# A change to a kernel

A Trainium2 kernel in raw Bass for eight cores. Each change is traced through the code before it is run; then its result is given, and at the end why.

## The inputs

From the reference program:

~~~python
kernel_name = 'mk_prb_d1_jaxref_1024_9348d3'
~~~

The reference program's inputs, by name, type and shape, before any split over the cores:

~~~text
L0_attn_h_t: float32 [8, 2048, 1024]
L0_attn_W_DQ: float32 [1024, 32]
L0_attn_b_DQ: float32 [32]
L0_attn_W_UQ: float32 [32, 1024]
L0_attn_b_UQ: float32 [1024]
L0_attn_W_DKV: float32 [1024, 32]
L0_attn_b_DKV: float32 [32]
L0_attn_W_UK: float32 [32, 1024]
L0_attn_b_UK: float32 [1024]
L0_attn_W_UV: float32 [32, 1024]
L0_attn_b_UV: float32 [1024]
L0_attn_W_QR: float32 [32, 256]
L0_attn_b_QR: float32 [256]
L0_attn_W_KR: float32 [1024, 32]
L0_attn_b_KR: float32 [32]
L0_attn_W_O: float32 [1024, 1024]
L0_attn_b_O: float32 [1024]
L0_ffn_router_w: float32 [8, 1024]
L0_ffn_router_b: float32 [8]
L0_ffn_temperature: float32 [1]
L0_ffn_wg: float32 [8, 1024, 2048]
L0_ffn_wp: float32 [8, 1024, 2048]
L0_ffn_wo: float32 [8, 2048, 1024]
~~~

## The kernel

This version passes the check below. Parts that the changes do not touch are left out, as marked.

~~~python
import math
import contextlib
import numpy as np
import ml_dtypes
import concourse.bass as bass
import concourse.mybir as mybir
F32 = mybir.dt.float32
BF16 = mybir.dt.bfloat16
F16 = mybir.dt.float16
I32 = mybir.dt.int32
AF = mybir.ActivationFunctionType
ALU = mybir.AluOpType
AX = mybir.AxisListType
D = 1024
DC = 32
DHR = 32
H = 8
DK = 128
E = 8
FF = 2048
EPS = 1e-5
SC = 1.0 / math.sqrt(DK + DHR)
CAP = 544
TC = 512
REG = 2048
ZMAX = 1e25
NW = 12
KB, KR, KT, KE, KV, KP, KI, KO, KD, KW = 0, 1, 9, 10, 34, 50, 51, 179, 307, 339
KF = KW + 768
BF = ml_dtypes.bfloat16
XSLOTS = 16
SEM_NAMES = (["qc", "qk", "qwo", "qc2", "xw", "sc", "as"]
             + ["x%d" % i for i in range(XSLOTS)]
             + ["ys%d" % i for i in range(8)] + ["xs%d" % i for i in range(5)] + ["al%d" % i for i in range(4)] + ["yg%d" % i for i in range(5)]
             + ["w%d" % i for i in range(NW)]
             + ["t_pre", "t_tr", "t_pj", "t_tm", "t_q", "t_s", "t_pv", "t_uz", "t_gt", "t_wp",
                "t_x", "t_r", "t_hr", "s_rr", "v_rr", "v_hr", "t_g", "t_p", "t_o", "t_wf", "t_y",
                "v_pre", "v_st", "v_nm", "v_tr", "v_tm", "v_q", "v_uz", "v_rz", "v_un", "v_g", "v_t",
                "v_h", "v_x", "v_ea", "v_y", "v_pc", "v_zf", "v_wc", "v_ob", "v_ls", "p_mv", "p_wm", "v_tk", "s_tr", "v_fl", "v_fl2", "t_zf",
                "s_sd", "s_xn", "p_xn", "s_q", "s_pj", "s_ex", "s_g", "s_relu", "s_uz", "v_er", "v_yb", "t_cb", "v_wl", "s_rs", "p_r"]
             + ["r_z", "r_x", "r_xn", "r_sc", "r_sl", "r_xs", "r_w", "r_wo", "r_tx", "r_vx", "r_tg", "r_tp", "r_sr", "r_vh",
                "r_to", "r_so", "r_st", "r_tq", "r_vq", "r_ts", "r_vm", "r_se", "r_te", "r_ve", "r_tu", "r_vz",
                "r_vu", "r_tn", "r_vn", "r_ty", "r_g", "r_pr", "r_vc", "r_vy", "r_y"])
GPOS = {-1: [("T1", 0)], 1: [("B1", 0)], 2: [("C", 0), ("PJ", 2)], 5: [("C", 1), ("PJ", 3)], 8: [("C", 2)], 15: [("RK", 0)], 22: [("LS", 0)]}
GSLOT = {("T1", 0): (0,), ("B1", 0): (0,), ("C", 0): (0,)}
def gate_steps(n):
    return GPOS.get(n, [])
V_TILES = [8, 10, 12, 13, 14, 15]
P_TILES = [3, 6, 9, 12, 14]
TOK_BANK = (3, 4, 3, 3)
def normed(i):
    np_ = len([x for x in P_TILES if x <= i])
    return np_, i + 1 - np_
def copied(i):
    nv = len([x for x in V_TILES if x <= i])
    return nv, i + 1 - nv
UNIT_OF = {_e: _e + 1 for _e in range(7)}
K1 = 1
QPOS = 12
XFRONT = {15: (0, 1), 16: (2, 3, 4)}
LWFT = 5
JORD = (0, 4, 1, 2, 3)
XAT = ((0,), (1,), (2, 3), (4,), ())
GFT = ((1, 2, 3, 4, 5), (10, 11, 12, 13, 14))
YB = {3: 0, 4: 1, 5: 2, 7: 3}
WE = 2
WFT = (9, 10, 11)
CFT = 12
YFT = (5, 6)
def key_tiles(e):
    if e not in UNIT_OF:
        return []
    return list(range(K1 if e == 0 else 0, 16))
def next_unit(e):
    return UNIT_OF.get(e + 1)
def projected(e, ft):
    if e not in YB or ft not in YFT:
        return []
    i = 4 * YB[e] + 2 * YFT.index(ft)
    return [i, i + 1]
def plan():
    where, before, last, order = {}, {}, {}, [0, 1, 2, 3]
    def use(u, allowed):
        k = [x for x in order if x in allowed][0]
        order.remove(k)
        order.append(k)
        where[u], before[u], last[k] = k, last.get(k), u
    use(("Q", 0), (2,))
    use(("S", 0), (2,))
    for g in gate_steps(-1):
        use(g, GSLOT[g])
    for n in range(16 + K1):
        if n % 16 == 0:
            use(("U", n // 16), (3,))
        for n2 in (2 * n, 2 * n + 1):
            if n2 >= 1:
                use(("S", n2), (0, 1, 2))
            for g in gate_steps(n2):
                use(g, GSLOT.get(g, (0, 1, 2)))
        if n == QPOS:
            use(("Q", 1), (0, 1, 2))
        for j in XFRONT.get(n, ()):
            use(("X", 0, j), (0, 1, 2))
    for e in range(E):
        u = UNIT_OF.get(e)
        kts = key_tiles(e)
        if u is not None and e >= 1:
            use(("U", u), (3,))
        for ft in range(16):
            g, p = ("G", e, ft), ("P", e, ft)
            use(p, (0, 1, 2))
            where[g], before[g] = where[p], before[p]
            if before[p] is not None and before[p][0] == "P":
                before[g] = ("G",) + before[p][1:]
            if ft < len(kts):
                for p in range(2):
                    use(("S", 32 * u + 2 * kts[ft] + p), (0, 1, 2))
            if ft % 8 == 7:
                use(("R", e, ft // 8), (0, 1, 2))
            if e == WE and ft in WFT:
                use(("W", WFT.index(ft)), (0, 1, 2))
            if e == WE and ft == CFT:
                use(("CB", 0), (0, 1, 2))
            if e == 0 and ft == LWFT:
                use(("LW", 0), (0, 1, 2))
            for i in projected(e, ft):
                use(("Y", i), (0, 1, 2))
        for q in range(5):
            use(("O", e, q), [k for k in (0, 1, 2) if q != 1 or k != where[("O", e, 0)]])
            if q == 0:
                use(("H", e), (0, 1, 2))
            if q == 2 and next_unit(e) is not None:
                use(("Q", next_unit(e)), (0, 1, 2))
            if e + 1 < E:
                for j in XAT[q]:
                    use(("X", e + 1, j), [k for k in ((0, 1, 2, 3) if q >= 2 else (0, 1, 2)) if k != where[("O", e, q)]])
    return where, before
def freed(use):
    k, i = use[0], use[1]
    if k == "Q":
        return ("v_q", i) if i >= 1 else ("s_q", 1)
    if k == "S":
        return "s_ex", i + 1
    if k == "U":
        return ("v_uz", 2 * i) if i >= 1 else ("s_uz", 2)
    if k == "T1":
        return "v_g", 6
    if k == "B1":
        return "v_g", 8
    if k == "C":
        return "v_g", 11 + 6 * i
    if k == "PJ":
        return "s_pj", 2 * i + 2
    if k == "RK":
        return "v_t", 20
    if k == "LS":
        return "v_ls", 3
    if k == "LW":
        return "v_wl", 1
    if k == "W":
        return "v_pre", (7, 8, 10)[i]
    if k == "CB":
        return "v_pre", 11
    if k == "Y":
        return "v_y", i + 1
    if k == "X":
        return "v_x", 5 * i + use[2] + 1
    if k == "R":
        return "v_rr", 2 * i + use[2] + 1
    if k == "H":
        return "v_hr", i + 1
    if k == "G":
        return "s_relu", 16 * i + use[2] + 1
    if k == "P":
        return "v_h", 16 * i + use[2] + 1
    if JORD[use[2]] == 4:
        return "v_er", 2 * i + 1
    return "v_ea", 5 * i + use[2] + 1
def build_nc(T):
    NT = T // 128
    NB = T // 512
    WHERE, BEFORE = plan()
    nc = bass.Bass("TRN2", target_bir_lowering=False)
    dx = nc.dram_tensor("x", [T, D], F32, kind="ExternalInput").ap()
    dy = nc.dram_tensor("y", [T, D], F32, kind="ExternalOutput").ap()
    dw = {}
    for nm, shp in [("wo_attn", [H * DK, D]), ("wg", [E, D, FF]), ("wp", [E, D, FF]), ("wexp", [E, FF, D]),
                    ("pw", [33, 4 * D]), ("pq", [33, H * DHR]), ("bo", [D]), ("pk", [128, KF])]:
        dw[nm] = nc.dram_tensor(nm, shp, F32, kind="ExternalInput").ap()
    dw["pb"] = nc.dram_tensor("pb", [128, 512], BF16, kind="ExternalInput").ap()
    dxn = nc.dram_tensor("xn_rows", [T, D // 2], I32, kind="Internal").ap()
    dxs2 = nc.dram_tensor("xs_all", [E * REG, D], BF16, kind="Internal").ap()
    dor2 = nc.dram_tensor("out_all", [E * REG, D], F32, kind="Internal").ap()
    with contextlib.ExitStack() as stack:
        en = stack.enter_context
        S = {}
        for nm, shp, dt in [
            ("cb", [128, 512], BF16), ("cf", [128, KW], F32), ("tok", [128, NT, 1], F32), ("io", [128, 5], F16), ("rb16", [128, 2 * NT], F16),
            ("wcat", [128, 8, 104], BF16),
# ... lines 200 to 213 left out
        ]:
            S[nm] = en(nc.sbuf_tensor("s_" + nm, shp, dt)).ap()
        pb = en(nc.psum_tensor("psum8", [128, 4096], F32)).ap()
        pbf = pb.bitcast(BF16)
        m = {s: en(nc.semaphore("sem_" + s)) for s in SEM_NAMES}
# ... lines 219 to 237 left out
        WO = S["yg"].rearrange("p a b -> p (a b)").bitcast(BF16).rearrange("p (c d) -> p c d", d=D)
# ... lines 239 to 273 left out
        def bank(b, w=512):
            return pb[:, b * 512: b * 512 + w]
        def bankb(b, w=1024):
            return pbf[:, b * 1024: b * 1024 + w]
        def slot(k):
            return pb[:, k * 1024:(k + 1) * 1024]
        @block.sync
        def _(q):
            def load_x(i):
                q.dma_start(out=xin[:, i % XSLOTS, :], in_=dx[i * 128:(i + 1) * 128, :]).then_inc(m["x%d" % (i % XSLOTS)], 16)
# ... lines 284 to 291 left out
            def store_y(i):
                q.wait_ge(m["p_r"], i + 1)
                q.dma_start(out=dy[i * 128:(i + 1) * 128, :], in_=xin[:, i, :]).then_inc(m["ys%d" % (i // 2)], 16)
            def store_xn(i):
                np_, ns = normed(i)
                if i in P_TILES:
                    q.wait_ge(m["p_xn"], np_)
                else:
                    q.wait_ge(m["s_xn"], ns)
                q.dma_start(out=dxn[i * 128:(i + 1) * 128, :], in_=xn[:, i, :].bitcast(I32)).then_inc(m["xw"], 16)
# ... lines 302 to 410 left out
            def rows_of_y(i):
                np_, ns = normed(i)
                if i in P_TILES:
                    g.wait_ge(m["p_xn"], np_)
                else:
                    g.wait_ge(m["s_xn"], ns)
                g.tensor_scalar(xin[:, i, :], xin[:, i, :], S["rsd"][:, i, 1:2], S["nmr"][:, i:i + 1],
                                ALU.mult, ALU.add).then_inc(m["p_r"], 1)
# ... lines 419 to 515 left out
        def _(t):
            def keep_busy(n, b):
                for _ in range(n):
                    t.matmul(bank(b), warm[:, 0:128], warm[:, 128:640], start=True, stop=True)
# ... lines 520 to 534 left out
            def prep_g():
                t.wait_ge(m["v_pre"], 5)
                for h in range(H):
                    mm = t.matmul(pb[64:97, 4 * 512 + h * 34:4 * 512 + h * 34 + 33], wuqT[:, h, 0:33],
                                  wukT[:, h, 0:33], start=True, stop=True)
                mm.then_inc(m["t_pre"], 1)
            def copied_tile(j):
                nv, ns = copied(j)
                if j in V_TILES:
                    t.wait_ge(m["v_tr"], nv)
                else:
                    t.wait_ge(m["s_tr"], ns)
            def token_major(j):
                B = j // 4
# ... lines 549 to 601 left out
            def take_q0():
                t.wait_ge(m["v_tm"], 4)
                q_proj(0)
            def scores(u, kt, p):
                n2 = 2 * (16 * u + kt) + p
                k = take(("S", n2))
                if kt == 0 and p == 0:
                    if u == 0:
                        t.wait_ge(m["s_q"], 1)
                    else:
                        t.wait_ge(m["v_q"], u)
                if u == 0 and kt % 4 == 0 and p == 0:
                    t.wait_ge(m["s_pj"], 2 * (kt // 4) + 2)
                for c in range(4):
                    o = kt * 128 + 32 * c
                    t.matmul(bank(2 * k)[32 * c:32 * c + 32, :], S["P96"][0:64, o:o + 32], S["qt"][0:64, u % 2, p, :],
                             start=True, stop=True)
                    mm = t.matmul(bank(2 * k + 1)[32 * c:32 * c + 32, :], S["kk2"][64:128, o:o + 32],
                                  S["qt"][64:128, u % 2, p, :], start=True, stop=True)
                mm.then_inc(m["t_s"], 1)
# ... lines 622 to 653 left out
            token_major(NT - 1)
            def values(u, kt):
                n = 16 * u + kt
                t.wait_ge(m["s_ex"], 2 * n + 2)
                if kt == 0:
                    take(("U", u))
                    if u == 0:
                        t.wait_ge(m["v_tm"], 2 * NB)
                for b, w in ((6, S["ckt"][:, kt, :]), (7, S["onesb"][:, 0:32])):
                    for j in range(4):
                        mm = t.matmul(pb[32 * j:32 * j + 32, b * 512:(b + 1) * 512], w,
                                      S["Eb"][:, (2 * n + j // 2) % 4, (j % 2) * 512:(j % 2 + 1) * 512],
                                      start=(kt == 0), stop=(kt == 15))
                mm.then_inc(m["t_pv"], 1)
            def out_proj(i):
                k = take(("Y", i))
                t.wait_ge(m["v_un"], 2 * (i // 4) + 2)
                for dh in range(2):
                    for gg in range(2):
                        mm = t.matmul(bank(2 * k + dh), S["un"][:, gg, i * 128:(i + 1) * 128],
                                      S["wpr"][:, gg, dh * 512:(dh + 1) * 512], start=(gg == 0), stop=(gg == 1))
                mm.then_inc(m["t_y"], 1)
            def bias_everywhere():
                k = take(("CB", 0))
                t.wait_ge(m["v_pre"], 10)
                for dh in range(2):
                    mm = t.matmul(bank(2 * k + dh), S["onesb"][32 * dh:32 * dh + 1, :], S["c0"][32 * dh:32 * dh + 1, :],
                                  start=True, stop=True)
                mm.then_inc(m["t_cb"], 1)
            def bias_rows(b, sem):
                for dh in range(2):
                    mm = t.matmul(bank(b + dh), S["onesb"][32 * dh:32 * dh + 1, :], S["c0"][32 * dh:32 * dh + 1, :],
                                  start=False, stop=True)
                mm.then_inc(m[sem], 1)
            def out_weights(i):
# ... lines 689 to 700 left out
                mm.then_inc(m["t_wp"], 1)
            def gating(n2):
                for nm, it in gate_steps(n2):
                    if nm == "T1":
                        k = take((nm, it))
# ... lines 706 to 717 left out
                        t.wait_ge(m["v_g"], 10 + 6 * it)
                        t.matmul(pb[:, k * 1024:k * 1024 + 8], S["onesf"], cs[:, 2, :],
                                 start=True, stop=True).then_inc(m["t_gt"], 1)
                    if nm == "PJ":
                        project(it, 2 * take((nm, it)))
                    if nm == "RK":
                        k = take((nm, it))
                        t.wait_ge(m["v_t"], 15)
                        o = k * 1024
                        t.matmul(pb[:, o:o + 128], S["ltri"], S["selb"], start=True, stop=False)
                        for sh in range(1, NT):
                            t.matmul(pb[:, o + 8 * sh:o + 128], S["onesb"], S["selb"][:, 0:128 - 8 * sh],
                                     start=False, stop=(sh == NT - 1))
                        t.wait_ge(m["v_t"], 17)
                        t.matmul(pb[:, o + 512:o + 520], S["onesb"], S["cnt"], start=True, stop=True
                                 ).then_inc(m["t_gt"], 1)
                    if nm == "LS":
                        k = take((nm, it))
                        for j in range(2 * NT):
                            if j == 0:
                                t.wait_ge(m["v_ob"], 2)
                            if j == NT:
                                t.wait_ge(m["v_ob"], 3)
                            mm = t.matmul(pb[:, k * 1024:k * 1024 + 40], obh[:, :, j], obv[:, j, :],
                                          start=(j == 0), stop=(j == 2 * NT - 1))
                        mm.then_inc(m["t_gt"], 1)
            def weight_lists():
                k = take(("LW", 0))
                t.wait_ge(m["v_pc"], 12)
                for j in range(2 * NT):
                    mm = t.matmul(pb[:, k * 1024:k * 1024 + 120], obh[:, :, j], obw[:, j, :],
                                  start=(j == 0), stop=(j == 2 * NT - 1))
                mm.then_inc(m["t_gt"], 1)
            def x_tile(e, j):
                k = take(("X", e, j))
                t.wait_ge(m["xs%d" % j], 16 * (e + 1))
                r = 128 if j < 4 else 32
                for c in range(8):
                    mm = t.transpose(bankb(2 * k)[:, c * 128:c * 128 + r], xsb[0:r, j, c:D:8], S["eyeb"][0:r, 0:r])
                mm.then_inc(m["t_x"], 1)
            gating(-1)
            for n in range(16 + K1):
                for p in range(2):
                    if n or p:
                        scores(n // 16, n % 16, p)
                    gating(2 * n + p)
                if n == QPOS:
                    q_proj(1)
                for j in XFRONT.get(n, ()):
                    x_tile(0, j)
                if n > 0:
                    values((n - 1) // 16, (n - 1) % 16)
            values(1, K1 - 1)
            def up(e, ft, i, nm, sem):
                k = take((nm, e, ft))
                for c in range(8):
                    wi = 4 * (ft // 8) + 2 * i + c // 4
                    if ft % 8 == 0 and c % 4 == 0:
                        t.wait_ge(m["w%d" % wi], 16 * (e + 1))
                    wt = ring[:, wi, :].rearrange("p (c f) -> p c f", c=4)
                    mm = t.matmul(bank(2 * k + i), wt[:, c % 4, (ft % 8) * 128:(ft % 8 + 1) * 128], S["xT"][:, c, 0:TC],
                                  start=(c == 0), stop=(c == 7))
                mm.then_inc(m[sem], 1)
            def up_rest(e, hf):
                k = take(("R", e, hf))
                for c in range(8):
                    for g4 in range(4):
                        wt = ring[:, 4 * hf + 2 * (g4 // 2) + c // 4, :].rearrange("p (c f) -> p c f", c=4)
                        mm = t.matmul(pb[32 * g4:32 * g4 + 32, 2 * k * 512:(2 * k + 1) * 512], S["xT"][:, c, TC:CAP],
                                      wt[:, c % 4, (g4 % 2) * 512:(g4 % 2 + 1) * 512], start=(c == 0), stop=(c == 7))
                mm.then_inc(m["t_r"], 1)
            def hidden_rest(e):
                k = take(("H", e))
                t.wait_ge(m["v_rr"], 2 * e + 2)
                for b in range(4):
                    mm = t.transpose(bankb(2 * k)[:, b * 128:(b + 1) * 128], S["hr"][:, b * 128:(b + 1) * 128], S["eyeb"])
                mm.then_inc(m["t_hr"], 1)
            def down(e, q):
                k = take(("O", e, q))
                j = JORD[q]
                for f in range(16):
                    if q == 0:
                        if f % 4 == 0:
                            t.wait_ge(m["w%d" % (8 + f // 4)], 16 * (e + 1))
                        t.wait_ge(m["v_h"], 16 * e + f + 1)
                        if f == 8:
                            hidden_rest(e)
                    wt = ring[:, 8 + f // 4, :].rearrange("p (f d) -> p f d", f=4)
                    for dh in range(2):
                        mm = t.matmul(pb[:, (2 * k + dh) * 512:(2 * k + dh + 1) * 512],
                                      hT[:, f, j * 128:(j + 1) * 128], wt[:, f % 4, dh * 512:(dh + 1) * 512],
                                      start=(f == 0), stop=(f == 15))
                    if q == 4 and f % 4 == 3 and f < 15:
                        mm.then_inc(m["t_wf"], 1)
                mm.then_inc(m["t_o"], 1)
            def down_last(e, q):
                k = take(("O", e, q))
                j = JORD[q]
                for dh in range(2):
                    for f in range(16):
                        wt = ring[:, 8 + f // 4, :].rearrange("p (f d) -> p f d", f=4)
                        mm = t.matmul(pb[:, (2 * k + dh) * 512:(2 * k + dh + 1) * 512],
                                      hT[:, f, j * 128:(j + 1) * 128], wt[:, f % 4, dh * 512:(dh + 1) * 512],
                                      start=(f == 0), stop=(f == 15))
                    mm.then_inc(m["t_o"], 1)
            def down_rest(e, q):
                k = take(("O", e, q))
                t.wait_ge(m["v_hr"], e + 1)
                for f4 in range(4):
                    wt = ring[:, 8 + f4, :].rearrange("p (f d) -> p f d", f=4)
                    for dh in range(2):
                        for g4 in range(4):
                            mm = t.matmul(pb[32 * g4:32 * g4 + 32, (2 * k + dh) * 512:(2 * k + dh + 1) * 512],
                                          hT[:, 4 * f4 + g4, 512:544], wt[:, g4, dh * 512:(dh + 1) * 512],
                                          start=(f4 == 0), stop=(f4 == 3))
                mm.then_inc(m["t_o"], 1)
            def range_flag():
                t.wait_ge(m["v_zf"], 3)
                t.wait_ge(m["v_uz"], 14)
                t.matmul(bank(6)[0:1, 0:1], cs[:, 0, 3:4], S["onesf"][:, 0:1], start=True, stop=True).then_inc(m["t_zf"], 1)
            for e in range(E):
                u = UNIT_OF.get(e)
                kts = key_tiles(e)
                t.wait_ge(m["v_x"], 5 * (e + 1))
                for ft in range(16):
                    up(e, ft, 0, "G", "t_g")
                    up(e, ft, 1, "P", "t_p")
                    if ft < len(kts):
                        scores(u, kts[ft], 0)
                        scores(u, kts[ft], 1)
                    if 0 < ft <= len(kts):
                        values(u, kts[ft - 1])
                    if ft % 8 == 7:
                        up_rest(e, ft // 8)
                    if ft == 15 and len(kts) == 16:
                        values(u, 15)
                    if e == WE and ft in WFT:
                        out_weights(WFT.index(ft))
                    if e == WE and ft == CFT:
                        bias_everywhere()
                    if e == 0 and ft == LWFT:
                        weight_lists()
                    for i in projected(e, ft):
                        out_proj(i)
                for q in range(5):
                    if JORD[q] == 4:
                        down_rest(e, q)
                    elif 5 * e + q == 5 * E - 1:
                        down_last(e, q)
                    else:
                        down(e, q)
                    if q == 2 and next_unit(e) is not None:
                        q_proj(next_unit(e))
                    if e + 1 < E:
                        for j in XAT[q]:
                            x_tile(e + 1, j)
                    elif q == 0:
                        range_flag()
            t.wait_ge(m["v_fl"], 1)
            bad = t.value_load(S["fl"][0:1, 1:2])
            with t.If(bad > 0):
                for b in range(E * 4):
                    t.wait_ge(m["r_xs"], 16 * (b + 1))
                    if b >= 1:
                        t.wait_ge(m["r_so"], 4 * b)
                    for j in range(4):
                        for c in range(8):
                            mm = t.transpose(bankb(j)[:, c * 128:(c + 1) * 128], rxs[:, j, c:D:8], S["eyeb"])
                    mm.then_inc(m["r_tx"], 1)
                    t.wait_ge(m["r_vx"], b + 1)
                    for ft in range(16):
                        n = 16 * b + ft
                        if n >= 1:
                            t.wait_ge(m["r_vh"], n)
                        if ft % 4 == 0:
                            t.wait_ge(m["r_w"], 16 * (8 * b + 2 * (ft // 4) + 2))
                        for i, sem in ((0, "r_tg"), (1, "r_tp")):
                            wt = rwc[:, i, :].rearrange("p (c f) -> p c f", c=8)
                            for c in range(8):
                                mm = t.matmul(bank(i), wt[:, c, (ft % 4) * 128:(ft % 4 + 1) * 128], S["xT"][:, c, 0:512],
                                              start=(c == 0), stop=(c == 7))
                            mm.then_inc(m[sem], 1)
                    t.wait_ge(m["r_vh"], 16 * (b + 1))
                    t.wait_ge(m["r_wo"], 16 * 4 * (b + 1))
                    for j in range(4):
                        n = 4 * b + j
                        if n >= 1:
                            t.wait_ge(m["r_so"], n)
                        for f in range(16):
                            wt = rwc[:, 2 + f // 4, :].rearrange("p (f d) -> p f d", f=4)
                            for dh in range(2):
                                mm = t.matmul(bank(2 + dh), hT[:, f, j * 128:(j + 1) * 128],
                                              wt[:, f % 4, dh * 512:(dh + 1) * 512], start=(f == 0), stop=(f == 15))
                        mm.then_inc(m["r_to"], 1)
                for i in range(NT):
                    for h in range(H):
                        n = H * i + h
                        if n >= 1:
                            t.wait_ge(m["r_vu"], n)
                        if n == 0:
                            t.wait_ge(m["r_so"], 16 * E)
                        qs = S["P96"][64:97, i * 128:(i + 1) * 128]
                        t.matmul(pb[0:64, 4 * 512:4 * 512 + 128], S["Gt"][64:97, h, :], qs, start=True, stop=True)
                        t.matmul(pb[0:1, 5 * 512:5 * 512 + 128], S["gcst"][64:97, h:h + 1], qs, start=True, stop=True
                                 ).then_inc(m["r_tq"], 1)
                        t.wait_ge(m["r_vq"], 2 * n + 2)
                        for k in range(4):
                            t.matmul(bank(k), rqs[0:64, :], S["P96"][0:64, k * 512:(k + 1) * 512], start=True, stop=False)
                            mm = t.matmul(bank(k), rcs[0:1, :], rrl[0:1, :], start=False, stop=True)
                        mm.then_inc(m["r_ts"], 1)
                        t.wait_ge(m["r_se"], n + 1)
                        for k in range(NT):
                            mm = t.transpose(bankb(4 + k // 8)[:, (k % 8) * 128:(k % 8 + 1) * 128],
                                             rE[:, k * 128:(k + 1) * 128], S["eyeb"])
                        mm.then_inc(m["r_te"], 1)
                        t.wait_ge(m["r_ve"], n + 1)
                        for k in range(NT):
                            mm = t.matmul(bank(6, 32), rET[:, k, :], S["ckt"][:, k, :], start=(k == 0), stop=(k == NT - 1))
                        mm.then_inc(m["r_tu"], 1)
                    t.wait_ge(m["r_vu"], H * (i + 1))
                    for gg in range(2):
                        mm = t.transpose(bankb(7)[:, gg * 128:(gg + 1) * 128], run[:, gg * 128:(gg + 1) * 128], S["eyeb"])
                    mm.then_inc(m["r_tn"], 1)
                    t.wait_ge(m["r_vn"], i + 1)
                    for dh in range(2):
                        for gg in range(2):
                            t.matmul(bank(4 + dh), S["un"][:, gg, i * 128:(i + 1) * 128],
                                     S["wpr"][:, gg, dh * 512:(dh + 1) * 512], start=(gg == 0), stop=False)
                    bias_rows(4, "r_ty")
                    t.wait_ge(m["r_vy"], i + 1)
        @block.vector
        def _(v):
            v.memset(S["epsc"], EPS).then_inc(m["v_pre"], 1)
            v.memset(S["P96"][96:97, :], 1.0).then_inc(m["v_pre"], 1)
            def joint_weights():
                v.wait_ge(m["qc2"], 2 * 16)
                for k in range(3):
                    v.tensor_copy(S["wcat"][:, :, 8 + 32 * k:40 + 32 * k], wst[:, k, :].rearrange("p (c w) -> p c w", c=8)
                                  ).then_inc(m["v_wc"], 1)
            def prep_evac():
                v.wait_ge(m["t_pre"], 2)
                v.tensor_copy(S["wcat"][:, :, 0:8], bankb(4)[:, 0:64].rearrange("p (c e) -> p c e", c=8)
                              ).then_inc(m["v_pre"], 1)
                v.tensor_copy(wuqT[:, :, 0:33], bankb(4)[:, 64:336].rearrange("p (h c) -> p h c", h=8)[:, :, 0:33]
                              ).then_inc(m["v_pre"], 1)
                v.wait_ge(m["t_pre"], 3)
                v.tensor_copy(wukT[:, :, 0:33], bankb(5)[:, 0:272].rearrange("p (h c) -> p h c", h=8)[:, :, 0:33])
                v.tensor_copy(wuvT[:, :, 0:33], bankb(5)[:, 272:544].rearrange("p (h c) -> p h c", h=8)[:, :, 0:33]
                              ).then_inc(m["v_pre"], 1)
            def prep_g():
                v.wait_ge(m["t_pre"], 4)
                gps = pb[64:97, 4 * 512:4 * 512 + 272].rearrange("p (h c) -> p h c", h=8)
                v.tensor_copy(S["Gt"][64:97, :, 0:32], gps[:, :, 0:32])
                v.tensor_copy(S["gcst"][64:97, :], gps[:, :, 32:33].squeeze(2)).then_inc(m["v_pre"], 1)
            tp = S["tmpB"]
            def temperature():
                v.tensor_scalar_max(tp[:, 1:2], S["cf"][:, KT:KT + 1], 0.1).then_inc(m["v_t"], 1)
                v.wait_ge(m["v_t"], 1)
                v.reciprocal(tp[:, 2:3], tp[:, 1:2]).then_inc(m["v_t"], 1)
                v.wait_ge(m["v_t"], 2)
                v.tensor_scalar(S["rbB"], S["cf"][:, KR:KR + 8], tp[:, 2:3], None, ALU.mult).then_inc(m["v_t"], 1)
                v.tensor_scalar(S["tok"].squeeze(2), S["cf"][:, KV:KV + NT], 128.0, S["cf"][:, KP:KP + 1], ALU.mult, ALU.add
                                ).then_inc(m["v_tk"], 1)
                v.tensor_copy(S["io"], iob[:, 0:5]).then_inc(m["v_tk"], 1)
            def stats(i):
                v.wait_ge(m["x%d" % i], 16)
                for k in range(2):
                    v.bn_stats(S["bst"][:, i % 4, 6 * k:6 * k + 6], xin[:, i, k * 512:(k + 1) * 512]
                               ).then_inc(m["v_st"], 1)
            def inverse_deviation(i):
                v.wait_ge(m["s_sd"], i + 1)
                v.reciprocal(S["rsd"][:, i, 0:1], S["rsd"][:, i, 1:2]).then_inc(m["v_nm"], 1)
            def mean_and_variance(i):
                v.wait_ge(m["v_st"], 3 * i + 2)
                v.bn_aggr(S["mv"][:, i, :], S["bst"][:, i % 4, :]).then_inc(m["v_st"], 1)
            def shift_and_scale(i):
                v.wait_ge(m["v_nm"], 2 * i + 1)
                v.tensor_scalar_add(S["rsd"][:, i, 1:2], S["rsd"][:, i, 0:1], 1.0)
                v.tensor_scalar(S["nmr"][:, i:i + 1], S["mv"][:, i, 0:1], S["rsd"][:, i, 0:1], -1.0, ALU.mult, ALU.mult
                                ).then_inc(m["v_nm"], 1)
            def evac_x(i):
                v.wait_ge(m["t_tr"], i + 1)
                B, j = i // 4, i % 4
                if B >= 2:
                    v.wait_ge(m["t_pj"], B - 1)
                o = (0, 1, 6, 7)[i % 4]
                v.tensor_copy(xbk[B % 2][:, :, j * 128:(j + 1) * 128], bankb(o).rearrange("p (c t) -> p c t", c=8)
                              ).then_inc(m["v_tr"], 1)
            def evac_tm(B):
                v.wait_ge(m["t_tm"], B + 1)
                tm = pb[:, TOK_BANK[B] * 512:TOK_BANK[B] * 512 + 160].rearrange("p (j c) -> p j c", j=4)
                v.scalar_tensor_tensor(lav[:, 4 * B:4 * B + 4, :], tm[:, :, 0:8], tp[:, 2:3],
                                       S["rbB"].unsqueeze(1).broadcast_to([128, 4, 8]), ALU.mult, ALU.add).then_inc(m["v_tm"], 1)
                v.tensor_tensor(S["ckt"][:, 4 * B:4 * B + 4, :], tm[:, :, 8:40],
                                S["cf"][:, KD:KD + 32].unsqueeze(1).broadcast_to([128, 4, 32]), ALU.add).then_inc(m["v_tm"], 1)
# ... lines 1013 to 1035 left out
            def b8(a):
                return a.broadcast_to([128, NT, 8])
            def over_tiles(a):
                return a.unsqueeze(1).broadcast_to([128, NT, 8])
# ... lines 1040 to 1077 left out
                def after():
                    v.wait_ge(m["v_t"], n[0])
                def done(ins):
                    ins.then_inc(m["v_t"], 1)
                    n[0] += 1
# ... lines 1083 to 1161 left out
            def lists_of(k):
                o = k * 1024
                v.wait_ge(m["t_gt"], 7)
                v.tensor_scalar(S["lst"], pb[:, o:o + 40], -1.0, 0.0, ALU.add, ALU.max).then_inc(m["v_ls"], 1)
            def scatter_lists(k):
                o = k * 1024
                v.tensor_scalar(S["lz"], pb[:, o:o + 40], 0.0, float(2 * T), ALU.is_equal, ALU.mult).then_inc(m["v_ls"], 1)
                v.wait_ge(m["v_ls"], 2)
                v.scalar_tensor_tensor(S["lsts"], pb[:, o:o + 40], -1.0, S["lz"], ALU.add, ALU.add).then_inc(m["v_ls"], 1)
# ... lines 1171 to 1181 left out
            def spread_pieces():
                pc = S["pc"]
                v.wait_ge(m["v_pc"], 6)
                for p in range(3):
                    v.tensor_tensor(opc[p], S["oh"].rearrange("p k (i e) -> p (k i) e", e=8),
                                    pc[:, p, :].unsqueeze(2).broadcast_to([128, 2 * NT, 8]), ALU.mult).then_inc(m["v_pc"], 1)
            def piece_columns(p):
                v.wait_ge(m["v_pc"], 7 + p)
                v.tensor_tensor(obw[:, :, 40 * p:40 * p + 40].rearrange("p j (e a) -> p j e a", a=5),
                                opc[p].unsqueeze(3).broadcast_to([128, 2 * NT, 8, 5]),
                                oa.unsqueeze(2).broadcast_to([128, 2 * NT, 8, 5]), ALU.mult).then_inc(m["v_pc"], 1)
            def slot_weights(k):
                v.wait_ge(m["t_gt"], 8)
                v.tensor_reduce(S["wl"], pb[:, k * 1024:k * 1024 + 120].rearrange("p (q c) -> p c q", q=3), axis=AX.X,
                                op=ALU.add).then_inc(m["v_wl"], 1)
                v.wait_ge(m["v_wl"], 1)
                v.tensor_scalar(S["wl"], S["wl"], 1.0 / 32768.0, None, ALU.mult).then_inc(m["v_wl"], 1)
            def evac_q(u, k):
                v.wait_ge(m["t_q"], u + 1)
                v.tensor_copy(S["qt"][:, u % 2, :, :].rearrange("p a b -> p (a b)"), slot(k)).then_inc(m["v_q"], 1)
            def copy_unit(u):
                v.wait_ge(m["t_pv"], 16 * (u + 1))
                v.wait_ge(m["v_un"], u)
                v.wait_ge(m["v_rz"], 2 * u)
                v.tensor_copy(S["ucp"], bank(6)).then_inc(m["v_uz"], 1)
                v.tensor_copy(S["zcp"], bank(7)).then_inc(m["v_uz"], 1)
            def invert_sums(u):
                if u >= 1:
                    v.wait_ge(m["v_uz"], 2 * u)
                else:
                    v.wait_ge(m["s_uz"], 2)
                v.reciprocal(S["rz"], S["zcp"]).then_inc(m["v_rz"], 1)
            def normalize_unit(u):
                qb, gg = u // 2, u % 2
                v.wait_ge(m["v_rz"], 2 * u + 1)
                v.tensor_tensor(S["un"][:, gg, qb * 512:(qb + 1) * 512], S["ucp"], S["rz"], ALU.mult
                                ).then_inc(m["v_un"], 1)
                v.reduce_max(S["zst"][:, u:u + 1], S["zcp"], axis=AX.X)
                v.tensor_reduce(S["zst"][:, 8 + u:9 + u], S["zcp"], axis=AX.X, op=ALU.min).then_inc(m["v_rz"], 1)
# ... lines 1221 to 1248 left out
            def add_projection(i):
                v.wait_ge(m["v_pre"], 11)
                v.wait_ge(m["al%d" % (i % 4)], 16 * (i // 4 + 1))
                v.tensor_tensor(yg[i % 4], yg[i % 4], c0b, ALU.add).then_inc(m["v_yb"], 1)
                v.wait_ge(m["v_yb"], i + 1)
                v.wait_ge(m["t_y"], i + 1)
                v.tensor_tensor(yg[i % 4], yg[i % 4], slot(WHERE[("Y", i)]), ALU.add).then_inc(m["v_y"], 1)
# ... lines 1256 to 1272 left out
            def evac_rows(e, j):
                k = WHERE[("X", e, j)]
                r = 128 if j < 4 else 32
                v.wait_ge(m["t_x"], 5 * e + j + 1)
                v.tensor_copy(S["xT"][:, :, j * 128:j * 128 + r], bankb(2 * k).rearrange("p (c t) -> p c t", c=8)[:, :, 0:r]
                              ).then_inc(m["v_x"], 1)
            def range_sums():
                v.reduce_max(cs[:, 0, 0:1], S["zst"][:, 0:8], axis=AX.X).then_inc(m["v_zf"], 1)
                v.tensor_reduce(cs[:, 0, 1:2], S["zst"][:, 8:16], axis=AX.X, op=ALU.min).then_inc(m["v_zf"], 1)
                v.wait_ge(m["v_zf"], 2)
                v.tensor_scalar(cs[:, 0, 0:1], cs[:, 0, 0:1], ZMAX, None, ALU.is_gt)
                v.tensor_scalar(cs[:, 0, 2:3], cs[:, 0, 1:2], 1.0 / ZMAX, None, ALU.is_lt).then_inc(m["v_fl2"], 1)
                v.wait_ge(m["v_fl2"], 1)
                v.tensor_tensor(cs[:, 0, 3:4], cs[:, 0, 0:1], cs[:, 0, 2:3], ALU.add).then_inc(m["v_zf"], 1)
            def set_flag():
                v.tensor_scalar(gs[0:1, 0, 6:7], gs[0:1, 0, 7:8], float(CAP), None, ALU.is_gt).then_inc(m["v_fl2"], 1)
                v.wait_ge(m["t_zf"], 1)
                v.wait_ge(m["v_fl2"], 2)
                v.tensor_tensor(gs[0:1, 0, 5:6], gs[0:1, 0, 6:7], bank(6)[0:1, 0:1], ALU.add).then_inc(m["v_fl2"], 1)
                v.wait_ge(m["v_fl2"], 3)
                v.tensor_scalar(S["fl"][0:1, 1:2], gs[0:1, 0, 5:6], 1.0, None, ALU.min).then_inc(m["v_fl"], 1)
            def rest_product(e, hf):
                o = WHERE[("R", e, hf)] * 1024
                hr = S["hr"][64 * hf:64 * hf + 64, :]
                v.wait_ge(m["s_rr"], 2 * e + hf + 1)
                v.tensor_tensor(hr, hr, pb[64:128, o:o + 512], ALU.mult).then_inc(m["v_rr"], 1)
            def hidden_rest(e):
                v.wait_ge(m["t_hr"], e + 1)
                v.tensor_copy(hT[:, :, TC:CAP].rearrange("p (b k) t -> p k b t", k=4),
                              bankb(2 * WHERE[("H", e)], 512).rearrange("p (k b t) -> p k b t", k=4, b=4)
                              ).then_inc(m["v_hr"], 1)
            for j in range(5):
                evac_rows(0, j)
            for e in range(E):
                for ft in range(16):
# ... lines 1308 to 1325 left out
                    if e == 0 and ft == 8:
                        normalize_unit(0)
                    if e == WE and ft in WFT:
                        weights(WFT.index(ft))
                    if e == WE and ft == CFT:
                        v.wait_ge(m["t_cb"], 1)
                        v.tensor_copy(c0b, slot(WHERE[("CB", 0)])).then_inc(m["v_pre"], 1)
                    for i in projected(e, ft):
                        add_projection(i)
                    if e + 1 == E and ft == 10:
                        range_sums()
                hidden_rest(e)
                for q in range(5):
                    add_expert(e, q)
                    if q == 2 and next_unit(e) is not None:
                        evac_q(next_unit(e), WHERE[("Q", next_unit(e))])
                    if e + 1 < E:
                        for j in XAT[q]:
                            evac_rows(e + 1, j)
                    elif q == 0:
                        set_flag()
                    if q == 0 and e in UNIT_OF:
                        copy_unit(UNIT_OF[e])
                    if q == 2 and e in UNIT_OF:
                        invert_sums(UNIT_OF[e])
                        normalize_unit(UNIT_OF[e])
            v.wait_ge(m["v_fl"], 1)
            bad = v.value_load(S["fl"][0:1, 1:2])
            with v.If(bad > 0):
                v.wait_ge(m["sc"], 80 * E - 16)
                n = 5 * (E - 1) + JORD[4]
                v.tensor_scalar(S["lsts"][:, n:n + 1], S["lsts"][:, n:n + 1], 0, T, ALU.mult, ALU.add
                                ).then_inc(m["r_sl"], 1)
                v.memset(rzr, 0.0).then_inc(m["r_sl"], 1)
                v.memset(rrl, 1.0).then_inc(m["r_sl"], 1)
                v.tensor_tensor(gk, S["rk"].rearrange("p (i e) -> p i e", e=8),
                                S["ec"][:, 2:3, :].broadcast_to([128, NT, 8]), ALU.add).then_inc(m["r_sl"], 1)
                v.wait_ge(m["r_sl"], 4)
                v.tensor_tensor(gexv, oh1, gk, ALU.mult).then_inc(m["r_sl"], 1)
                v.tensor_tensor(lav, oh2, gk, ALU.mult).then_inc(m["r_sl"], 1)
                v.wait_ge(m["r_sl"], 6)
                v.reduce_sum(gs[:, :, 0:1], gexv, axis=AX.X).then_inc(m["r_sl"], 1)
                v.reduce_sum(gs[:, :, 1:2], lav, axis=AX.X).then_inc(m["r_sl"], 1)
                v.wait_ge(m["r_sl"], 8)
                v.tensor_copy(rsl.rearrange("p k i -> p i k"), gs[:, :, 0:2]).then_inc(m["r_sl"], 1)
                for b in range(E * 4):
                    v.wait_ge(m["r_tx"], b + 1)
                    for j in range(4):
                        ins = v.tensor_copy(S["xT"][:, :, j * 128:(j + 1) * 128], bankb(j).rearrange("p (c t) -> p c t", c=8))
                    ins.then_inc(m["r_vx"], 1)
                    for ft in range(16):
                        n = 16 * b + ft
                        v.wait_ge(m["r_sr"], n + 1)
                        v.wait_ge(m["r_tp"], n + 1)
                        v.tensor_tensor(hT[:, ft, 0:512], S["rl"][:, 0, 0:512], bank(1), ALU.mult).then_inc(m["r_vh"], 1)
                for i in range(NT):
                    for h in range(H):
                        n = H * i + h
                        v.wait_ge(m["r_tq"], n + 1)
                        v.tensor_copy(rqs[0:64, :], pb[0:64, 4 * 512:4 * 512 + 128]).then_inc(m["r_vq"], 1)
                        v.tensor_copy(rcs[0:1, :], pb[0:1, 5 * 512:5 * 512 + 128]).then_inc(m["r_vq"], 1)
                        v.wait_ge(m["r_ts"], n + 1)
                        v.reduce_max(rst[:, 0:1], pb[:, 0:T], axis=AX.X).then_inc(m["r_vz"], 1)
                        v.wait_ge(m["r_vz"], 2 * n + 1)
                        v.tensor_scalar(rst[:, 1:2], rst[:, 0:1], -SC, None, ALU.mult).then_inc(m["r_vm"], 1)
                        v.wait_ge(m["r_te"], n + 1)
                        v.tensor_copy(rET.rearrange("p k q -> p (k q)"), pbf[:, 4 * 1024:6 * 1024]).then_inc(m["r_ve"], 1)
                        v.reciprocal(rst[:, 3:4], rst[:, 2:3]).then_inc(m["r_vz"], 1)
                        v.wait_ge(m["r_tu"], n + 1)
                        v.wait_ge(m["r_vz"], 2 * n + 2)
                        if h == 0 and i >= 1:
                            v.wait_ge(m["r_tn"], i)
                        v.tensor_scalar(run[:, h * 32:(h + 1) * 32], bank(6, 32), rst[:, 3:4], None, ALU.mult
                                        ).then_inc(m["r_vu"], 1)
                    v.wait_ge(m["r_tn"], i + 1)
                    v.tensor_copy(S["un"][:, :, i * 128:(i + 1) * 128], bankb(7)[:, 0:256].rearrange("p (k q) -> p k q", k=2)
                                  ).then_inc(m["r_vn"], 1)
                    v.wait_ge(m["r_pr"], i + 1)
                    v.wait_ge(m["r_g"], 32 * (i + 1))
                    xt = rgx[:, 0, :]
                    for k in range(2):
                        if k == 1:
                            v.wait_ge(m["r_vc"], 2 * i + 1)
                        v.scalar_tensor_tensor(xt, rgg[:, k, :], S["w12"][:, k, i:i + 1], xt, ALU.mult, ALU.add
                                               ).then_inc(m["r_vc"], 1)
                    v.wait_ge(m["r_vc"], 2 * i + 2)
                    v.wait_ge(m["r_ty"], i + 1)
                    v.tensor_tensor(xt, xt, pb[:, 4 * 512:6 * 512], ALU.add).then_inc(m["r_vy"], 1)
        @block.scalar
        def _(s):
            def evac_pj(B):
                if B == 0:
                    s.wait_ge(m["qc2"], 2 * 16)
                b = 2 if B < 2 else 2 * WHERE[("PJ", B)]
                s.wait_ge(m["t_pj"], B + 1)
                s.activation(out=S["P96"][0:96, B * 512:(B + 1) * 512], in_=pb[0:96, b * 512:(b + 1) * 512],
                             func=AF.Identity, bias=S["bcat"]).then_inc(m["s_pj"], 1)
                s.activation(out=S["kk2"][64:128, B * 512:(B + 1) * 512], in_=pb[0:64, b * 512:(b + 1) * 512],
                             func=AF.Identity, bias=S["bcat"][0:64, :]).then_inc(m["s_pj"], 1)
            def evac_x(i):
                s.wait_ge(m["t_tr"], i + 1)
                B, j = i // 4, i % 4
                if B >= 2:
                    s.wait_ge(m["t_pj"], B - 1)
                o = (0, 1, 6, 7)[i % 4]
                s.activation(out=xbk[B % 2][:, :, j * 128:(j + 1) * 128],
                             in_=bankb(o).rearrange("p (c t) -> p c t", c=8), func=AF.Copy).then_inc(m["s_tr"], 1)
            def sqrt(i):
                if i == 0:
                    s.wait_ge(m["v_pre"], 1)
                s.wait_ge(m["v_st"], 3 * i + 3)
                s.activation(out=S["rsd"][:, i, 1:2], in_=S["mv"][:, i, 1:2], func=AF.Sqrt, bias=S["epsc"]
                             ).then_inc(m["s_sd"], 1)
            sqrt(0)
            sqrt(1)
            for i in range(NT):
                if i + 2 < NT:
                    sqrt(i + 2)
                if i not in P_TILES:
                    s.wait_ge(m["v_nm"], 2 * i + 2)
                    s.activation(out=xn[:, i, :], in_=xin[:, i, :], func=AF.Identity, bias=S["nmr"][:, i:i + 1],
                                 scale=S["rsd"][:, i, 0:1]).then_inc(m["s_xn"], 1)
                if i >= 2 and i - 2 not in V_TILES:
                    evac_x(i - 2)
                if i in (9, 12):
                    evac_pj((9, 12).index(i))
            s.wait_ge(m["t_q"], 1)
            s.activation(out=S["qt"][:, 0, :, :].rearrange("p a b -> p (a b)"), in_=slot(WHERE[("Q", 0)]), func=AF.Copy
                         ).then_inc(m["s_q"], 1)
            s.activation(out=S["tmpB"][:, 3:4], in_=S["epsc"], func=AF.Exp)
            def exp(n2):
                s.wait_ge(m["t_s"], n2 + 1)
                s.activation(out=S["Eb"][:, n2 % 4, :], in_=slot(WHERE[("S", n2)]), func=AF.Exp, scale=SC
                             ).then_inc(m["s_ex"], 1)
            def gate_exp(wait):
                s.wait_ge(m["v_g"], wait)
                s.activation(out=S["gex"], in_=S["la"], func=AF.Exp).then_inc(m["s_g"], 1)
            for n2 in range(32 + 2 * K1):
                exp(n2)
                if n2 == 0:
                    gate_exp(2)
                if n2 == 1:
                    gate_exp(8)
                if n2 in (2, 5):
                    evac_pj(2 if n2 == 2 else 3)
                if n2 == 33:
                    s.wait_ge(m["t_pv"], 16)
                    s.activation(out=S["ucp"], in_=bank(6), func=AF.Copy).then_inc(m["s_uz"], 1)
                    s.activation(out=S["zcp"], in_=bank(7), func=AF.Copy).then_inc(m["s_uz"], 1)
            for e in range(E):
                u = UNIT_OF.get(e)
                kts = key_tiles(e)
                for ft in range(16):
                    k = WHERE[("G", e, ft)]
                    n = 16 * e + ft
                    s.wait_ge(m["t_g"], n + 1)
                    if n >= 2:
                        s.wait_ge(m["v_h"], n - 1)
                    s.activation(out=S["rl"][:, n % 2, :], in_=bank(2 * k), func=AF.Relu).then_inc(m["s_relu"], 1)
                    if ft < len(kts):
                        exp(32 * u + 2 * kts[ft])
                        exp(32 * u + 2 * kts[ft] + 1)
                    if ft % 8 == 7:
                        hf = ft // 8
                        s.wait_ge(m["t_r"], 2 * e + hf + 1)
                        s.activation(out=S["hr"][64 * hf:64 * hf + 64, :], in_=bank(2 * WHERE[("R", e, hf)])[0:64, :],
                                     func=AF.Relu).then_inc(m["s_rr"], 1)
                q = JORD.index(4)
                s.wait_ge(m["t_o"], 5 * e + q + 1)
                if e + 1 < E:
                    s.wait_ge(m["t_x"], 5 * (e + 1) + 2)
                s.activation(out=rs, in_=slot(WHERE[("O", e, q)])[64:128, :], func=AF.Copy).then_inc(m["s_rs"], 1)
            s.wait_ge(m["v_fl"], 1)
            bad = s.value_load(S["fl"][0:1, 1:2])
            with s.If(bad > 0):
                s.wait_ge(m["r_sl"], 9)
                for i in range(NT):
                    s.wait_ge(m["r_x"], 16 * (i + 1))
                    if i >= 1:
                        s.wait_ge(m["r_sc"], 32 * i)
                    s.activation(out=rxn, in_=rgx[:, 0, :], func=AF.Identity, bias=S["nmr"][:, i:i + 1],
                                 scale=S["rsd"][:, i, 0:1]).then_inc(m["r_xn"], 1)
                for b in range(E * 4):
                    for ft in range(16):
                        n = 16 * b + ft
                        s.wait_ge(m["r_tg"], n + 1)
                        if n >= 1:
                            s.wait_ge(m["r_vh"], n)
                        s.activation(out=S["rl"][:, 0, 0:512], in_=bank(0), func=AF.Relu).then_inc(m["r_sr"], 1)
                    for j in range(4):
                        n = 4 * b + j
                        s.wait_ge(m["r_to"], n + 1)
                        if n >= 1:
                            s.wait_ge(m["r_st"], 16 * n)
                        s.activation(out=S["yg"][:, 0, :], in_=pb[:, 2 * 512:4 * 512], func=AF.Copy).then_inc(m["r_so"], 1)
                for n in range(NT * H):
                    s.wait_ge(m["r_vm"], n + 1)
                    s.activation(out=rE, in_=pb[:, 0:T], func=AF.Exp, bias=rst[:, 1:2], scale=SC,
                                 accum_out=rst[:, 2:3]).then_inc(m["r_se"], 1)
    return nc
def make_in_map(x_core, inputs):
    f32 = np.float32
    mm = {"x": np.ascontiguousarray(np.asarray(x_core, f32))}
    key = {
        "wo_attn": "L0_attn_W_O", "bo": "L0_attn_b_O",
        "wg": "L0_ffn_wg", "wp": "L0_ffn_wp", "wexp": "L0_ffn_wo",
    }
    for k, src in key.items():
        mm[k] = np.ascontiguousarray(np.asarray(inputs[src], f32))
    def arr(nm):
        return np.asarray(inputs[nm], f32)
    eye, ones = np.eye(128, dtype=f32), np.ones((128, 128), f32)
    iota = np.broadcast_to(np.arange(128, dtype=f32)[None], (128, 128))
    mm["pb"] = np.concatenate([eye, ones, np.triu(ones, 1), iota], axis=1).astype(BF)
    pk = np.zeros((128, KF), f32)
    for k, nm in enumerate(("W_DKV", "W_KR", "W_DQ")):
        pk[:, KW + 256 * k:KW + 256 * (k + 1)] = arr("L0_attn_" + nm).reshape(128, 256)
        pk[32 * k:32 * (k + 1), KB] = arr("L0_attn_b_" + nm[2:])
    pk[:, KR:KR + 8] = arr("L0_ffn_router_b")[None]
    pk[:, KT] = arr("L0_ffn_temperature")[0]
    pk[:, KE:KE + 24] = np.concatenate([8.0 - np.arange(8), float(CAP) * np.arange(8), float(REG) * np.arange(8)])[None]
    pk[:, KV:KV + 16] = np.arange(16)[None]
    pk[:, KP] = np.arange(1, 129)
    pk[:, KI:KI + 128] = eye
    pk[:, KO:KO + 128] = ones
    pk[:, KD:KD + 32] = arr("L0_attn_b_DKV")[None]
    mm["pk"] = pk
    pw = np.zeros((33, 4, D), f32)
    for k, nm in enumerate(("UQ", "UK", "UV")):
        pw[0:32, k] = arr("L0_attn_W_" + nm)
        pw[32, k] = arr("L0_attn_b_" + nm)
    pw[0:8, 3] = arr("L0_ffn_router_w")
    mm["pw"] = pw.reshape(33, 4 * D)
    mm["pq"] = np.concatenate([arr("L0_attn_W_QR"), arr("L0_attn_b_QR")[None]], axis=0)
    return mm
def kernel(**inputs):
    from concourse.bass_utils import run_bass_kernel_spmd
    x = np.asarray(inputs["L0_attn_h_t"], np.float32)
    B, T, _ = x.shape
    nc = build_nc(T)
    in_maps = [make_in_map(x[b], inputs) for b in range(B)]
    res = run_bass_kernel_spmd(nc, in_maps, core_ids=list(range(B)))
    return np.stack([np.asarray(r["y"], np.float32) for r in res.results], axis=0)
~~~

## The check

Each version is built for the chip and then run in the instruction-level simulator with its race detector on. The run must end, and the outputs must be finite and agree with the reference within bounds. A version can fail by a data race, a semaphore race, a deadlock, NaN or inf, wrong values, a read of memory that it has not written, or a refusal by the build. The simulator fills memory that was never written with NaN and refuses most reads of bytes that still belong to an earlier tile.

## Change 1, to the kernel above

~~~diff
--- before.py
+++ after.py
@@ -64,9 +64,9 @@
 GFT = ((1, 2, 3, 4, 5), (10, 11, 12, 13, 14))
 YB = {3: 0, 4: 1, 5: 2, 7: 3}
 WE = 2
-WFT = (9, 10, 11)
-CFT = 12
-YFT = (5, 6)
+WFT = (9, 11, 13)
+CFT = 15
+YFT = (5, 7)
 def key_tiles(e):
     if e not in UNIT_OF:
         return []
@@ -845,8 +845,10 @@
                     if ft < len(kts):
                         scores(u, kts[ft], 0)
                         scores(u, kts[ft], 1)
-                    if 0 < ft <= len(kts):
-                        values(u, kts[ft - 1])
+                    if ft % 2 == 1:
+                        for i in (ft - 2, ft - 1):
+                            if 0 <= i < len(kts):
+                                values(u, kts[i])
                     if ft % 8 == 7:
                         up_rest(e, ft // 8)
                     if ft == 15 and len(kts) == 16:
@@ -1455,6 +1457,8 @@
             s.activation(out=S["tmpB"][:, 3:4], in_=S["epsc"], func=AF.Exp)
             def exp(n2):
                 s.wait_ge(m["t_s"], n2 + 1)
+                if n2 >= 4:
+                    s.wait_ge(m["t_pv"], n2 // 2 - 1)
                 s.activation(out=S["Eb"][:, n2 % 4, :], in_=slot(WHERE[("S", n2)]), func=AF.Exp, scale=SC
                              ).then_inc(m["s_ex"], 1)
             def gate_exp(wait):
~~~

### Trace

1. The hunks in order.
 - Constants: `WFT` (9,10,11) to (9,11,13), `CFT` 12 to 15, `YFT` (5,6) to (5,7). They touch `plan()` (PSUM slots 0 to 2, two banks each), `out_weights`, `bias_everywhere`, `out_proj`, `weights`, the `c0b` copy, `add_projection`, and semaphores `t_wp`, `t_cb`, `t_y`, `v_pre`, `v_y`.
 - Tensor loop: `values` runs on odd `ft` only, for indices ft-2 and ft-1. It touches `Eb` reads, banks 6 and 7, `s_ex`, `t_pv`.
 - Scalar `exp`: for n2 >= 4 a new wait on `t_pv` at n2//2 - 1, before the write of `Eb[:, n2 % 4, :]`.

2. Is every key tile still accumulated once and in order?
 - e=1, 16 tiles: ft=1 gives i=-1 (skipped) and 0; ft=3 gives 1, 2; ft=7 gives 5, 6; ft=15 gives 13, 14, then `if ft == 15 and len(kts) == 16: values(u, 15)`. That is 0 to 15.
 - e=0, kts = 1..15: ft=1 gives kts[0]=1; ft=15 gives kts[13]=14 and kts[14]=15. Tile 0 of unit 1 came from `values(1, K1 - 1)`. The extra call is skipped at length 15.
 - e=7 has no tiles.
 The start flag still falls on kt 0 and the stop on kt 15, and `t_pv` reaches 16(u+1) for `copy_unit`. Accumulation is intact.

3. Why does the order of `Eb` need a look? Slot n2 % 4 is last read by n2-4, which belongs to tile n2//2 - 2. Previously `values` of tile ft-2 preceded `scores` of ft on the tensor queue, so `t_s` covered it. Now at ft=3 the scores of tile 3 come before `values` of tile 1, so `t_s` no longer protects exp of tile 3.
 The added wait: u=2, tile 3, n2=70, threshold 34. `t_pv` is 34 after global tile 33, which is tile 1 of unit 2. n2=71 also gives 34. First case n2=4: threshold 1, after tile 0, whose reads covered slots 0 and 1. Last n2=255: threshold 126, after tile 125; n2-4 = 251 is in tile 125. The increment sits on the last matmul, and the Trainium skill (TensorE) says matmuls complete in program order. The overwrite is ordered exactly.

4. Can that wait close a cycle in the expert loop? exp(ft) needs `values(ft-2)`, which needs `s_ex` of exp(ft-2). With LRU over three slots, an ordinary ft uses P, S, S, so the scores and the P of ft need exps of ft-1 at latest.
 - ft=2: scores need exp(1), which needs the preceding unit's tile 15, done.
 - ft=3: scores need exp(2), which needs values(0), issued at ft=1. Then values(1) needs exp(1), and values(2) needs exp(2); both can run. exp(3) is released by values(1).
 - ft=4: scores need exp(3), which needs values(1), issued at ft=3.
 - ft=15: values(13), values(14); exp(15) is released by values(13); `up_rest` needs slot P(15), freed by `v_h` through a relu ahead of exp(15); then values(15) runs.
 The scalar queue is strict FIFO, so relu(ft+1) sits behind exp(ft); for odd ft the tensor queue reaches values(ft-2) after scores(ft) without needing relu(ft+1). No cycle.

5. e=0, indices offset by one: ft=0 has n2=34, threshold 16, all of unit 0. ft=1 has 36, threshold 17, tile 0 of unit 1 from the front. ft=2 has 38, threshold 18, kts[0] issued at ft=1. Open supply at every trip.

6. The front also gets the wait. exp of tile n needs values(n-2), issued at the end of trip n-1, before scores(n).
 - n2=4: values(0) is at the end of n=1. Gates between: after S4, S5, C1, the PJ 3 use falls on S4's slot and needs exp(4), already satisfiable.
 - n=16: S32, S33 then X 2, 3, 4 reuse slots of S32 and S33; exp(33) has threshold 15, `values(0, 14)` at the end of n=15. The scalar wait for `t_pv` 16 follows exp(33), and `values(0, 15)` follows those x tiles.
 The front cannot lock.

7. `values(u, 0)` calls `take(("U", u))` at ft=1, as before. Its predecessor in slot 3 is an X tile, whose release comes from vector work before the expert begins (`v_x` 5(e+1) is waited at the top). Closed.

8. The moved W and CB uses. Plan, tensor and vector loops all read the same constants, so slots match. Does plan order equal tensor order? At e=2, ft=15: plan P, S, S, R, CB; code up, scores, `up_rest`, `bias_everywhere`. CB lands on S(15,0)'s slot and waits for exp(15,0), released by values(13) already issued. W at 9, 11, 13 lands on P's slot, freed by `v_h`. S(10,1) then reuses W 0's slot at `v_pre` 7, which `weights(0)` supplies after the product of ft=9. `bias_everywhere` waits `v_pre` 10, after the third W. X(3,0) takes CB's slot and waits `v_pre` 11, produced in the vector's ft=15 body before `hidden_rest`. `c0b` is first read at e=3, ft=5, after `v_pre` 11. The bodies of `out_weights` and `weights`, and the memory behind `c0b`, are left out.

9. The moved Y uses. At e=3, ft=7: plan R then Y 2, Y 3; code `up_rest` then `out_proj`. R takes P(7)'s slot, the Ys take S(7,0) and S(7,1), needing exp(7), which needs values(5), issued at ft=7 before `out_proj`. At ft=5, Y 1 needs exp(5,0), so values(3), also issued. The next P(8) reuses R's slot at `v_rr`, and the scores of ft=8 wait `v_y`. Indices still run 4*YB + 0..3, so `v_y` and `t_y` count in the same order. e=7 has no scores: Y 15 falls on P(7)'s slot, released by `v_h` without later tensor work. `v_un` thresholds are met by units finished before e=3, 4, 5, 7. `gather_y` and `scatter_y` are left out; on the printed side `add_projection` waits on `al` counts per index, unchanged.

10. Semaphore soundness: `t_pv` is incremented only by the tensor queue and never cleared in the printed lines; the scalar wait is a plain threshold. No new operand or allocation appears.

11. Weighing: the riskiest access is exp's write of `Eb` slot n2 % 4 before the delayed `values` read, closed exactly by `s.wait_ge(m["t_pv"], n2 // 2 - 1)`, whose producer is always reachable. The residual risk is in left-out buffer sharing around `c0b` and the weights. The forecast is a pass.

Verdict before the run: it passes the check (chance of passing: 88 in 100).

### Result

The version passed the check.

## Why change 1 passed

A near version failed with a data race:

~~~text
RaceCondition: Single-core race (core 0)
WRITE(s_Eb) without proper synchronization with prior op READ(s_Eb) which is PE instruction #1034, but this WRITE is only synchronized with PE instructions through #1021.
Prior Instruction I-3282 :  PE Matmult out=[dt.float32@psum8_set+3584:[[4096, 32], [1, 512]]] in=[dt.bfloat16@s_Eb_set:[[4096, 128], [1, 512]], dt.bfloat16@s_cb_set+128:[[512, 128], [1, 32]]] start_tensor_calc=False stop_tensor_calc=False tile_size=(128, 32) tile_position=(0, 0) 
[cut]
~~~

From that version to this one:

~~~diff
--- before.py
+++ after.py
@@ -1458,4 +1458,6 @@
             def exp(n2):
                 s.wait_ge(m["t_s"], n2 + 1)
+                if n2 >= 4:
+                    s.wait_ge(m["t_pv"], n2 // 2 - 1)
                 s.activation(out=S["Eb"][:, n2 % 4, :], in_=slot(WHERE[("S", n2)]), func=AF.Exp, scale=SC
                              ).then_inc(m["s_ex"], 1)
~~~

The place most easily broken is the four-slot ring `Eb`. `exp(n2)` overwrites slot `n2 % 4`, last read by `values` for the tile of n2-4. In the kernel before the change, `values(u, kts[ft - 1])` at each `ft` put tile ft-2's reads ahead of the scores of `ft`, so the wait on `t_s` covered them. With `values` called only at odd `ft`, the scores of an odd `ft` precede `values(u, kts[ft - 2])` on PE.

The near version lacks only the wait `s.wait_ge(m["t_pv"], n2 // 2 - 1)`, and the message names WRITE(s_Eb) against a PE READ(s_Eb), #1034, with synchronization only through #1021. The matmul printed writes psum8+3584, bank 7, and reads `Eb` at offset 0, slot 0. Slot 0 means an even tile, and the late tile `kts[ft - 2]` of an odd `ft` is even only in expert 0, whose key tiles start at 1.

For example, at ft=3 `exp(40)` rewrites slot 0, which tile 18 (unit 1, key tile 2) reads. The threshold is 40 // 2 - 1 = 19, reached when tile 18's last matmul increments `t_pv`. The rule comes from the code and the message: a rewrite on another engine needs a wait from which its last reader's completion follows. The Trainium skill adds that matmuls complete in program order.

On a chip. No chip run of this version is shown, and a pass in the simulator leaves that open.

The trace in hindsight. Step 3 decided it: it found that `t_s` no longer covers the ring and tied the new threshold to the tile of n2-4. The near version's race confirms that cause. Recounted, n2=4 gives 1, n2=70 and 71 give 34, and n2=255 gives 126; all are right. One clause of step 6 is false: by `plan()`, X 2 takes the slot of X 1, and only X 3 and X 4 reuse the slots of S32 and S33. X 1 is freed by `v_x`, so the step's argument about exp(33) stands.

The run settles the deadlock questions of steps 4 to 6 and the moved slot uses of steps 8 and 9 in the simulator. Steps 8 and 9 rested partly on left-out bodies: `out_weights`, `weights`, the memory behind `c0b`, `gather_y` and `scatter_y`. The pass covers them but does not show their lines.

To carry over. When reads of a rotating buffer are moved later on their queue, check whether the writer's existing wait still follows the last read of the slot it rewrites, and whether any added wait counts exactly that reader and can be met without the writer.
